# A change to a kernel

A Trainium2 kernel in Tile for eight cores. Each change is traced through the code before it is run; then its result is given, and at the end why.

## The kernel

This version passes the check below.

~~~python
import heapq
import math
import concourse.bass as bass
import concourse.tile as tile
from concourse import mybir
from concourse.masks import make_identity
F32 = mybir.dt.float32
BF16 = mybir.dt.bfloat16
ACT = mybir.ActivationFunctionType
ALU = mybir.AluOpType
AX = mybir.AxisListType
ALL = ("core_a", "core_b", "hbm")
GROUPS = [list(range(8))]
MAGIC = 12582912.0
SHIFT, BOUND = 50.0, 120.0
NB, S, SKV, DIM, CD, H, D, FF = 4, 100, 361, 512, 256, 16, 128, 2048
CH = [(0, 128), (128, 128), (256, 105)]
NBUF = {"k": 2, "s": 2, "a": 2, "m": 1, "w": 1}
def input_shard_spec():
    return {
        "x": (ALL, None, None),
        "ctx_1024": (ALL, None, None),
        "L0_ffn_w_gate": (ALL, None),
        "L0_ffn_w_up": (ALL, None),
        "L0_ffn_w_down": (None, ALL),
    }
def kernel(tc: tile.TileContext, ins: dict, outs: list) -> None:
    nc = tc.nc
    V, A, P, T, SY = nc.vector, nc.scalar, nc.gpsimd, nc.tensor, nc.sync
    x, ctx = ins["x"], ins["ctx_1024"]
    out = outs[0]
    with tc.sbuf_pool(name="pp", bufs=1) as pp, tc.psum_pool(name="psum", bufs=1) as ps:
        wpool = tc.sbuf_pool(name="wp", bufs=1)
        wp = wpool.__enter__()
        def bank(tag, shape, dt=F32):
            return ps.tile(shape, dt, tag=tag, name="ps_" + tag, bufs=NBUF[tag])
        A.preload_act_table_set("natural_log_exp_and_others")
        x_sb = pp.tile([S, NB, DIM], BF16, name="x_sb")
        wo = pp.tile([128, H, DIM], BF16, name="wo")
        gat = pp.tile([128, 8, 3072], BF16, name="gat")
        loc = wp.tile([128, 3072], BF16, name="loc")
        wq = pp.tile([128, 4, H * D], BF16, name="wq")
        wk = pp.tile([128, 2, H * D], BF16, name="wk")
        wv = pp.tile([128, 2, H * D], BF16, name="wv")
        ctxn = pp.tile([128, NB, 3, CD], BF16, name="ctxn")
        ctxTs = {}
        xnT = pp.tile([128, 4, NB, S], BF16, name="xnT")
        g2 = pp.tile([128, 2], BF16, name="g2")
        gs = pp.tile([128, 1], F32, name="gs")
        gg = pp.tile([128, 2], BF16, name="gg")
        tgx = pp.tile([128, 2], F32, name="tgx")
        ws = pp.tile([128, 3], F32, name="ws")
        idq = pp.tile([S, S], F32, name="idq")
        idq3 = pp.tile([S, S], F32, name="idq3")
        cst = pp.tile([128, 4], F32, name="cst")
        wgn = wp.tile([128, 2, DIM], BF16, name="wgn")
        wun = wp.tile([128, 2, DIM], BF16, name="wun")
        wdn = wp.tile([128, 4, 256], BF16, name="wdn")
        dens = pp.tile([S, 16, 4], F32, name="dens")
        gsf = pp.tile([128, 1], F32, name="gsf")
        gb = pp.tile([128, 1], F32, name="gb")
        bad = pp.tile([128, 1], F32, name="bad")
        okc = pp.tile([S, 8, 1], F32, name="okc")
        flag = pp.tile([1, 1], mybir.dt.int32, name="flag")
        mcx = pp.tile([S, NB], F32, name="mcx")
        x1 = pp.tile([S, NB, DIM], F32, name="x1")
        identf = pp.tile([128, 128], F32, name="identf")
        identb = pp.tile([128, 128], BF16, name="identb")
        make_identity(nc, identb[:])
        V.tensor_copy(identf[:], identb[:])
        wqv = ins["L0_xattn_Wq"][:, :].rearrange("(c p) n -> p c n", p=128)
        wkv = ins["L0_xattn_Wk"][:, :].rearrange("(c p) n -> p c n", p=128)
        wvv = ins["L0_xattn_Wv"][:, :].rearrange("(c p) n -> p c n", p=128)
        def ld_ctx(b, e):
            e.dma_start(out=ctxn[:, b, 0:2, :], in_=ctx[b, 0:256, :].rearrange("(j p) c -> p j c", p=128))
            e.dma_start(out=ctxn[0:105, b, 2, :], in_=ctx[b, 256:361, :])
        def ld_w(t, v, g):
            SY.dma_start(out=t[:, :, g * 512:(g + 1) * 512], in_=v[:, :, g * 512:(g + 1) * 512])
        A.dma_start(out=x_sb[:, 0, :], in_=x[0, :, :])
        ld_ctx(0, SY)
        ld_w(wk, wkv, 0)
        ld_w(wq, wqv, 0)
        P.dma_start(out=g2[:, 0:1], in_=ins["L0_xattn_gq"][:].rearrange("(p o) -> p o", o=1))
        P.dma_start(out=g2[:, 1:2], in_=ins["L0_xattn_gk"][:].rearrange("(p o) -> p o", o=1))
        P.dma_start(out=gg[:, 0:1], in_=ins["g_xattn"][:].rearrange("(p o) -> p o", p=1).broadcast_to([128, 1]))
        P.dma_start(out=gg[:, 1:2], in_=ins["g_ffn"][:].rearrange("(p o) -> p o", p=1).broadcast_to([128, 1]))
        ld_w(wk, wkv, 1)
        ld_w(wq, wqv, 1)
        SY.dma_start(out=x_sb[:, 1:4, :], in_=x[1:4, :, :].rearrange("b s d -> s b d"))
        ld_w(wv, wvv, 0)
        SY.dma_start(out=wgn[:], in_=ins["L0_ffn_w_gate"][:, :].rearrange("(j p) c -> p j c", p=128))
        SY.dma_start(out=wun[:], in_=ins["L0_ffn_w_up"][:, :].rearrange("(j p) c -> p j c", p=128))
        SY.dma_start(out=wdn[:], in_=ins["L0_ffn_w_down"][:, :].rearrange("(j p) c -> p j c", p=128))
        for g in range(2, 4):
            ld_w(wk, wkv, g)
            ld_w(wq, wqv, g)
            ld_w(wv, wvv, g - 1)
        ld_w(wv, wvv, 3)
        for b in range(1, NB):
            ld_ctx(b, SY)
        SY.dma_start(out=wo[:], in_=ins["L0_xattn_Wo"][:, :].rearrange("(h p) n -> p h n", p=128))
        onesb = pp.tile([128, 1], BF16, name="onesb")
        V.memset(onesb[:], 1.0)
        onesf = pp.tile([128, 128], F32, name="onesf")
        V.memset(onesf[:], 1.0 / (FF * DIM))
        magic = pp.tile([128, 1], F32, name="magic")
        V.memset(magic[:], MAGIC)
        kqs = []
        for i in range(6):
            t = pp.tile([128, 384], BF16, name=f"kq{i}")
            V.memset(t[:, SKV:384], 0.0)
            kqs.append(t)
        cur = [0]
        def cp(dst, src, e):
            if e == "x":
                e = "v" if cur[0] in hot else "a"
            if e == "a":
                A.activation(dst, src, ACT.Copy)
            else:
                V.tensor_copy(dst, src)
        hot = set()
        def rsqrt(dst, src, scale):
            A.activation(dst, src, ACT.Ln, scale=scale, bias=1e-5)
            A.activation(dst, dst, ACT.Exp, scale=-0.5)
        def ln1(b):
            st = pp.tile([S, 6], F32, name="st", bufs=2)
            mv = pp.tile([S, 2], F32, name="mv", bufs=2)
            rs = pp.tile([S, 1], F32, name="rs", bufs=2)
            V.bn_stats(st[:], x_sb[:, b, :])
            V.bn_aggr(mv[:], st[:])
            yield 0.3 if b == 0 else 1
            rsqrt(rs[:], mv[:, 1:2], 1.0)
            yield 0.4 if b == 0 else 1
            xn = pp.tile([S, DIM], BF16, name="xn", bufs=2)
            V.tensor_scalar(xn[:], x_sb[:, b, :], mv[:, 0:1], rs[:], op0=ALU.subtract, op1=ALU.mult)
            yield 0.4 if b == 0 else 1.7
            pt = bank("s", [128, 4, S], BF16)
            for c in range(4):
                T.transpose(pt[:, c, :], xn[:, c * 128:(c + 1) * 128], identb[:S, :S])
            A.activation(xnT[:, :, b, :], pt[:], ACT.Copy)
        def ctx_t(b):
            pt = bank("s", [128, 2, 384], BF16)
            for c in range(2):
                for (o, n) in CH:
                    T.transpose(pt[:, c, o:o + n], ctxn[:n, b, o // 128, c * 128:(c + 1) * 128], identb[:n, :n])
            ctxTs[b] = pp.tile([128, 2, 384], BF16, name="ctxT", bufs=2)
            cp(ctxTs[b][:, :, 0:SKV], pt[:, :, 0:SKV], "v" if b else "a")
        def bcast(dst, col, n=S):
            T.matmul(dst, col.broadcast_to([n, 128]), identb[:n, :n], start=True, stop=True)
        part = pp.tile([128, 3, 2], F32, name="part")
        parts = pp.tile([128, 8, 6], F32, name="parts")
        thr = pp.tile([128, 6], F32, name="thr")
        def wabs():
            for i, w in enumerate((wgn, wun, wdn)):
                for hf in range(2):
                    jk = wp.tile([128, 512], BF16, name="jk", bufs=1)
                    src = w[:].rearrange("p a b -> p (a b)")[:, hf * 512:(hf + 1) * 512]
                    if hf == 0:
                        A.activation(jk[:], src, ACT.Abs, accum_out=part[:, i, hf:hf + 1])
                    else:
                        V.tensor_reduce(part[:, i, hf:hf + 1], src, axis=AX.X, op=ALU.add, apply_absolute_value=True)
                    yield 0.5
            with tc.collective(replica_groups=GROUPS, shared_outs=[parts[:]], sems=1) as cc:
                (recv,) = cc.sems
                inc = cc.remote_dma_broadcast_einops(parts[:], part[:].rearrange("p f h -> p (f h)"), remote_sem=recv, repeat="R p f -> S p R f")
                cc.wait_inc(recv, inc, acquire=[parts[:]])
        def wquant():
            tot = pp.tile([128, 3], F32, name="tot")
            V.tensor_reduce(tot[:], parts[:].rearrange("p r (f h) -> p f r h", h=2), axis=AX.XY, op=ALU.add)
            pm = bank("w", [128, 3])
            T.matmul(pm[:], onesf[:], tot[:], start=True, stop=True)
            yield 0.3
            V.tensor_scalar(ws[:], pm[:], 1e-5, None, op0=ALU.max)
            V.tensor_scalar(thr[:, 0:3], ws[:], 0.5, None, op0=ALU.mult)
            V.tensor_scalar(thr[:, 3:6], ws[:], -0.5, None, op0=ALU.mult)
            V.tensor_scalar(cst[:, 0:1], ws[:, 0:1], 0.15, -1.0, op0=ALU.min, op1=ALU.mult)
            V.scalar_tensor_tensor(bad[:], ws[:, 0:1], 0.15, bad[:], op0=ALU.is_gt, op1=ALU.max)
            V.tensor_tensor(cst[:, 1:2], ws[:, 0:1], ws[:, 1:2], op=ALU.mult)
            V.tensor_scalar(cst[:, 2:3], ws[:, 2:3], 1.0 / 127.0, None, op0=ALU.mult)
            V.tensor_scalar(idq[:], identf[:S, :S], cst[:S, 1:2], 127.0, op0=ALU.mult, op1=ALU.mult)
            V.tensor_scalar(idq3[:], identf[:S, :S], ws[:S, 1:2], 127.0, op0=ALU.mult, op1=ALU.mult)
        def wquant_v(i, half):
            w = (wgn, wun, wdn)[i]
            if i < 2:
                src = w[:, half, :].rearrange("p (d e) -> p d e", d=4)
            else:
                src = w[:, :, half * 128:(half + 1) * 128]
            lo = wp.tile([128, 4, 128], BF16, name="lo", bufs=2)
            wt = wp.tile([128, 4, 128], BF16, name="wt", bufs=3)
            V.tensor_scalar(lo[:], src, thr[:, 3 + i:4 + i], None, op0=ALU.is_lt)
            V.scalar_tensor_tensor(wt[:], src, thr[:, i:i + 1], lo[:], op0=ALU.is_gt, op1=ALU.subtract)
            yield 1.1
            pt = bank("s", [128, 4, 128], BF16)
            for d in range(4):
                T.transpose(pt[:, d, :], wt[:, d, :], identb[:])
            if i < 2:
                dst = loc[:, i * 1024:(i + 1) * 1024].rearrange("p (d e) -> p d e", d=4)[:, :, half * 128:(half + 1) * 128]
            else:
                dst = loc[:, 2048 + half * 512:2048 + (half + 1) * 512].rearrange("p (d e) -> p d e", d=4)
            cp(dst, pt[:], "av"[half])
        def wgather():
            with tc.collective(replica_groups=GROUPS, shared_outs=[gat[:]], sems=1) as cc:
                (recv,) = cc.sems
                inc = cc.remote_dma_broadcast_einops(gat[:], loc[:], remote_sem=recv, repeat="R p f -> S p R f")
                cc.wait_inc(recv, inc, acquire=[gat[:]])
        U = [{} for _ in range(16)]
        oTs = {}
        def q_mm(u):
            b, g = u // 4, u % 4
            pq = bank("a", [128, 4, S])
            for hl in range(4):
                h = g * 4 + hl
                for c in range(4):
                    T.matmul(pq[:, hl, :], wq[:, c, h * D:(h + 1) * D], xnT[:, c, b, :], start=c == 0, stop=c == 3)
            qb = pp.tile([128, 4, S], BF16, name="qb", bufs=3)
            cp(qb[:], pq[:], "a")
            U[u]["qb"] = qb
            yield 1.2
            q2 = pp.tile([128, 4, S], BF16, name="q2", bufs=2)
            V.tensor_tensor(q2[:], qb[:], qb[:], op=ALU.mult)
            U[u]["qb"], U[u]["q2"] = qb, q2
        def norms(u):
            m = U[u]["m"]
            for hl in range(4):
                T.matmul(m[:S, 12 + hl:13 + hl], U[u]["q2"][:, hl, :], onesb[:], start=True, stop=True)
            rk = pp.tile([128, 12], F32, name="rk", bufs=3)
            rf = pp.tile([S, 4], F32, name="rf", bufs=2)
            rq = pp.tile([S, 4], BF16, name="rq", bufs=2)
            A.activation(rf[:], m[:S, 12:16], ACT.Ln, scale=1.0 / D, bias=1e-5)
            A.activation(rk[:], m[:, 0:12], ACT.Ln, scale=1.0 / D, bias=1e-5)
            A.activation(rq[:], rf[:], ACT.Exp, scale=-0.5)
            A.activation(rk[:], rk[:], ACT.Exp, scale=-0.5)
            U[u]["rk"], U[u]["rq"] = rk, rq
        def q_norm(u, gs=gs):
            qb, rq = U[u]["qb"], U[u]["rq"]
            pb = bank("a", [128, 4, S])
            for hl in range(4):
                bcast(pb[:, hl, :], rq[:, hl:hl + 1])
            qn = pp.tile([128, 4, S], BF16, name="qn", bufs=2)
            V.scalar_tensor_tensor(qn[:], qb[:], gs[:], pb[:], op0=ALU.mult, op1=ALU.mult)
            U[u]["qn"] = qn
        def k_mm(u, hl):
            b, g = u // 4, u % 4
            h = g * 4 + hl
            if hl == 0:
                U[u]["kts"], U[u]["kqs"] = [], []
                U[u]["m"] = bank("m", [128, 20])
            pk = bank("k", [128, SKV])
            for c in range(2):
                T.matmul(pk[:], wk[:, c, h * D:(h + 1) * D], ctxTs[b][:, c, 0:SKV], start=c == 0, stop=c == 1)
            kt = pp.tile([128, SKV], BF16, name="kt", bufs=13)
            V.tensor_copy(kt[:], pk[:])
            kq = kqs[(u * 4 + hl) % 6]
            if hl == 0:
                A.activation(kq[:, 0:SKV], pk[:], ACT.Square)
            else:
                e = V if hl == 3 and cur[0] not in hot else P
                e.tensor_tensor(kq[:, 0:SKV], kt[:], kt[:], op=ALU.mult)
            U[u]["kts"].append(kt)
            U[u]["kqs"].append(kq)
        def k_ss(u, hl):
            for j in range(3):
                T.matmul(U[u]["m"][:, hl * 3 + j:hl * 3 + j + 1], U[u]["kqs"][hl][:, j * 128:(j + 1) * 128], onesb[:], start=True, stop=True)
        def score(u, hl, safe=False):
            kts, rk, qn = U[u]["kts"], U[u]["rk"], U[u]["qn"]
            if hl == 0:
                U[u]["pT"] = pp.tile([128, 3, 4, S], BF16, name="pT", bufs=2)
            pT = U[u]["pT"]
            sc = bank("s", [128, 3, S])
            for j, (o, n) in enumerate(CH):
                T.matmul(sc[:n, j, :], kts[hl][:, o:o + n], qn[:, hl, :], start=True, stop=True)
            if safe:
                sf = fp.tile([128, 4, S], F32, name="hs", bufs=2)
                pr = bank("w", [S, SKV])
                for j, (o, n) in enumerate(CH):
                    V.tensor_scalar(sf[:n, j, :], sc[:n, j, :], rk[:n, hl * 3 + j:hl * 3 + j + 1], None, op0=ALU.mult)
                    T.transpose(pr[:, o:o + n], sf[:n, j, :], identf[:n, :n])
                top = fp.tile([S, 1], F32, name="top", bufs=2)
                V.tensor_reduce(top[:], pr[:], axis=AX.X, op=ALU.max)
                pb = bank("w", [128, S])
                T.matmul(pb[:], top[:].broadcast_to([S, 128]), identf[:S, :S], start=True, stop=True)
                for j, (o, n) in enumerate(CH):
                    V.tensor_tensor(sf[:n, j, :], sf[:n, j, :], pb[:n, :], op=ALU.subtract)
                    A.activation(pT[:n, j, hl, :], sf[:n, j, :], ACT.Exp)
                return
            for j, (o, n) in enumerate(CH):
                A.activation(pT[:n, j, hl, :], sc[:n, j, :], ACT.Exp, scale=rk[:n, hl * 3 + j:hl * 3 + j + 1], bias=-SHIFT)
        def den(u):
            pT = U[u]["pT"]
            sm = pp.tile([128, 4, S], BF16, name="sm", bufs=2)
            e = P if u < 15 else V
            e.tensor_tensor(sm[:], pT[:, 0], pT[:, 1], op=ALU.add)
            e.tensor_tensor(sm[0:105], sm[0:105], pT[0:105, 2], op=ALU.add)
            U[u]["sm"] = sm
        def den_mm(u):
            sm = U[u]["sm"]
            m = U[u + 3].get("m") if u + 3 < 16 else None
            if m is None:
                m = bank("m", [128, 20])
            for hl in range(4):
                T.matmul(m[:S, 16 + hl:17 + hl], sm[:, hl, :], onesb[:], start=True, stop=True)
            V.tensor_scalar(dens[:, u, :], m[:S, 16:20], 1e-35, None, op0=ALU.max)
            rd = pp.tile([S, 4], BF16, name="rd", bufs=2)
            with nc.allow_low_precision("bf16 multiplier of a bf16 matmul"):
                V.reciprocal(rd[:], dens[:, u, :])
            U[u]["rd"] = rd
        def check_range():
            ok = pp.tile([S, 64], F32, name="ok")
            okn = pp.tile([S, 1], F32, name="okn")
            V.tensor_scalar(ok[:], dens[:].rearrange("p u h -> p (u h)"), 1e-30, None, op0=ALU.is_ge)
            V.tensor_reduce(okn[:], ok[:], axis=AX.X, op=ALU.add)
            with tc.collective(replica_groups=GROUPS, shared_outs=[okc[:]], sems=1) as cc:
                (recv,) = cc.sems
                inc = cc.remote_dma_broadcast_einops(okc[:], okn[:], remote_sem=recv, repeat="R p f -> S p R f")
                cc.wait_inc(recv, inc, acquire=[okc[:]])
            yield 3
            pf = bank("m", [1, 8])
            T.matmul(pf[:], onesf[:S, 0:1], okc[:, :, 0], start=True, stop=True)
            cnt = pp.tile([1, 1], F32, name="cnt")
            V.tensor_reduce(cnt[:], pf[:], axis=AX.X, op=ALU.add)
            V.scalar_tensor_tensor(flag[:], cnt[:], (8 * S * 64 - 0.5) / (FF * DIM), bad[0:1, :], op0=ALU.is_lt, op1=ALU.max)
        def pv(u, c):
            b, pT = u // 4, U[u]["pT"]
            if c == 0:
                U[u]["am"] = pp.tile([128, 2, 4, S], BF16, name="am", bufs=2)
            pa = bank("a", [128, 4, S])
            for j, (o, n) in enumerate(CH):
                T.matmul(pa[:], ctxn[:n, b, j, c * 128:(c + 1) * 128], pT[:n, j, :, :], start=j == 0, stop=j == 2)
            cp(U[u]["am"][:, c], pa[:], "x" if c == 0 else "a")
        def den_b(u):
            pb = bank("a", [128, 4, S])
            for hl in range(4):
                bcast(pb[:, hl, :], U[u]["rd"][:, hl:hl + 1])
            rb = pp.tile([128, 4, S], BF16, name="rb", bufs=2)
            A.activation(rb[:], pb[:], ACT.Copy)
            U[u]["rb"] = rb
        def o_mm(u):
            b, g = u // 4, u % 4
            po = bank("a", [128, 4, S])
            for hl in range(4):
                h = g * 4 + hl
                for c in range(2):
                    T.matmul(po[:, hl, :], wv[:, c, h * D:(h + 1) * D], U[u]["am"][:, c, hl, :], start=c == 0, stop=c == 1)
            if g == 0:
                oTs[b] = pp.tile([128, H, S], BF16, name="oT", bufs=2)
            V.tensor_tensor(oTs[b][:, g * 4:g * 4 + 4, :], po[:], U[u]["rb"][:], op=ALU.mult)
        F = [{} for _ in range(NB)]
        def wo_mm(b, i):
            if i == 0:
                F[b]["pw"] = bank("w", [S, DIM])
            pw = F[b]["pw"]
            for h in range(4 * i, 4 * i + 4):
                T.matmul(pw[:], oTs[b][:, h, :], wo[:, h, :], start=h == 0, stop=h == H - 1)
        def ln2(b):
            dl = (1.25, 1, 0.8, 0.5) if b < 3 else (0.55, 0.6, 0.4, 0)
            pw = F[b]["pw"]
            V.scalar_tensor_tensor(x1[:, b, :], pw[:], tgx[:S, 0:1], x_sb[:, b, :], op0=ALU.mult, op1=ALU.add)
            st = pp.tile([S, 6], F32, name="st2", bufs=2)
            mv = pp.tile([S, 2], F32, name="mv2", bufs=2)
            rs = pp.tile([S, 1], F32, name="rs2", bufs=2)
            V.bn_stats(st[:], x1[:, b, :])
            V.bn_aggr(mv[:], st[:])
            yield dl[0]
            rsqrt(rs[:], mv[:, 1:2], 1.0)
            y = fp.tile([S, DIM], F32, name="y", bufs=2)
            V.tensor_scalar(y[:], x1[:, b, :], mv[:, 0:1], None, op0=ALU.subtract)
            mx = pp.tile([S, 1], F32, name="mx", bufs=2)
            V.tensor_reduce(mx[:], y[:], axis=AX.X, op=ALU.max, apply_absolute_value=True)
            yield dl[1]
            V.tensor_scalar(mcx[:, b:b + 1], mx[:], rs[:], 1e-5, op0=ALU.mult, op1=ALU.max)
            r = pp.tile([S, 1], F32, name="r", bufs=2)
            V.reciprocal(r[:], mcx[:, b:b + 1])
            V.tensor_scalar(r[:], r[:], 127.0, rs[:], op0=ALU.mult, op1=ALU.mult)
            yield dl[3]
            yf = y
            A.activation(yf[:], y[:], ACT.Identity, scale=r[:], bias=magic[:S])
            yield dl[2]
            xq = fp.tile([S, DIM], BF16, name="xq", bufs=2)
            V.tensor_scalar(xq[:], yf[:], MAGIC + 127.0, MAGIC, op0=ALU.min, op1=ALU.subtract)
            V.tensor_scalar(xq[:], xq[:], mcx[:, b:b + 1], 1.0 / 127.0, op0=ALU.mult, op1=ALU.mult)
            F[b]["xq"] = xq
        def xq_t(b):
            xq = F[b]["xq"]
            px = bank("s", [128, 4, S], BF16)
            for c in range(4):
                T.transpose(px[:, c, :], xq[:, c * 128:(c + 1) * 128], identb[:S, :S])
            xqT = fp.tile([128, 4, S], BF16, name="xqT", bufs=2)
            A.activation(xqT[:], px[:], ACT.Copy)
            F[b]["xqT"] = xqT
            F[b]["ht"] = fp.tile([128, 16, S], F32, name="ht", bufs=2)
            F[b]["m4"] = fp.tile([128, 4, S], F32, name="m4", bufs=2)
        def gate_up(b, f0, tag, silu):
            xqT, ht = F[b]["xqT"], F[b]["ht"]
            pg = bank(tag, [128, 2, 2, S])
            for w in range(2):
                for i in range(2):
                    for d in range(4):
                        o = w * 1024 + d * 256 + i * 128
                        T.matmul(pg[:, w, i, :], gat[:, f0 // 2, o:o + 128], xqT[:, d, :], start=d == 0, stop=d == 3)
            sg = fp.tile([128, 2, S], F32, name="sg", bufs=3)
            if silu:
                A.activation(sg[:], pg[:, 0], ACT.Silu, scale=ws[:, 0:1])
                yield 0.25
                V.tensor_tensor(ht[:, f0:f0 + 2, :], sg[:], pg[:, 1], op=ALU.mult)
                yield 0.3
            else:
                up = fp.tile([128, 2, S], F32, name="up", bufs=3)
                cp(up[:], pg[:, 1], "av"[f0 // 2 % 2] if b < 2 else "a")
                A.activation(sg[:], pg[:, 0], ACT.Exp, scale=cst[:, 0:1])
                yield 0.4
                V.tensor_tensor(up[:], up[:], pg[:, 0], op=ALU.mult)
                A.activation(sg[:], sg[:], ACT.Ln, bias=1.0)
                yield 0.15
                A.activation(sg[:], sg[:], ACT.Exp, scale=-1.0)
                yield 0.3
                V.tensor_tensor(ht[:, f0:f0 + 2, :], sg[:], up[:], op=ALU.mult)
                yield 0.6
            m4 = F[b]["m4"]
            if f0 in (2, 6, 10):
                V.tensor_reduce(m4[:, f0 // 4, :], ht[:, f0 - 2:f0 + 2, :].rearrange("p f t -> p t f"), axis=AX.X, op=ALU.max, apply_absolute_value=True)
            if f0 == 12:
                V.tensor_reduce(m4[:, 3, :], ht[:, 12:14, :].rearrange("p f t -> p t f"), axis=AX.X, op=ALU.max, apply_absolute_value=True)
                V.tensor_tensor(m4[:, 0:2, :], m4[:, 0:2, :], m4[:, 2:4, :], op=ALU.max)
                V.tensor_tensor(m4[:, 0, :], m4[:, 0, :], m4[:, 1, :], op=ALU.max)
            if f0 == 14:
                V.tensor_reduce(m4[:, 2, :], ht[:, 14:16, :].rearrange("p f t -> p t f"), axis=AX.X, op=ALU.max, apply_absolute_value=True)
        def quant(b, full=False):
            pt = bank("s", [S, 2, 128])
            T.transpose(pt[:, 0, :], F[b]["m4"][:, 0, :], identf[:])
            T.transpose(pt[:, 1, :], F[b]["m4"][:, 2, :], identf[:])
            mh = pp.tile([S, 1], F32, name="mh", bufs=2)
            wsc = ws[:S, 1:2] if full else cst[:S, 1:2]
            V.tensor_reduce(mh[:], pt[:], axis=AX.XY, op=ALU.max)
            V.tensor_scalar(mh[:], mh[:], wsc, 1e-5, op0=ALU.mult, op1=ALU.max)
            rr = pp.tile([S, 1], F32, name="rr", bufs=2)
            V.reciprocal(rr[:], mh[:])
            F[b]["rr"], F[b]["mh"] = rr, mh
        def quant_b(b, dl=1.0, full=False):
            ht, mh = F[b]["ht"], F[b]["mh"]
            pb = bank("s", [128, 1, S])
            T.matmul(pb[:, 0, :], F[b]["rr"][:].broadcast_to([S, 128]), (idq3 if full else idq)[:], start=True, stop=True)
            so = pp.tile([S, 1], F32, name="so", bufs=2)
            V.tensor_scalar(so[:], mh[:], cst[:S, 2:3], tgx[:S, 1:2], op0=ALU.mult, op1=ALU.mult)
            F[b]["so"] = so
            rb = pb
            hq = fp.tile([128, 16, S], BF16, name="hq", bufs=1)
            F[b]["hq"] = hq
            for f in range(0, 16, 4):
                yield dl
                hs = fp.tile([128, 4, S], F32, name="hs", bufs=2)
                V.tensor_tensor(hs[:], ht[:, f:f + 4, :], rb[:].broadcast_to([128, 4, S]), op=ALU.mult)
                V.tensor_scalar(hq[:, f:f + 4, :], hs[:], MAGIC, MAGIC, op0=ALU.add, op1=ALU.subtract)
        def down(b, i):
            if i == 0:
                F[b]["po"] = bank("w", [S, DIM])
            po, hq = F[b]["po"], F[b]["hq"]
            for f in range(4 * i, 4 * i + 4):
                o = 2048 + (f % 2) * 512
                T.matmul(po[:], hq[:, f, :], gat[:, f // 2, o:o + 512], start=f == 0, stop=f == 15)
        def out_b(b):
            po, so = F[b]["po"], F[b]["so"]
            ob = fp.tile([S, DIM], BF16, name="ob", bufs=2)
            V.scalar_tensor_tensor(ob[:], po[:], so[:], x1[:, b, :], op0=ALU.mult, op1=ALU.add)
            F[b]["ob"] = ob
        def send(b):
            ob = F[b]["ob"]
            ev = fp.tile([S, 8, DIM], BF16, name="ev", bufs=1)
            with tc.collective(replica_groups=GROUPS, shared_outs=[ev[:]], sems=1) as cc:
                (recv,) = cc.sems
                inc = cc.remote_dma_broadcast_einops(ev[:], ob[:], remote_sem=recv, repeat="R p f -> S p R f")
                cc.wait_inc(recv, inc, acquire=[ev[:]])
            SY.dma_start(out=out[:, :, :].rearrange("(r b) s d -> b s r d", r=8)[b], in_=ev[:])
        ET = mybir.EngineType
        fp, fpool = None, []
        plan, plan_n = [], []
        def at(t, *fs):
            for f in fs:
                heapq.heappush(plan, (t, len(plan_n), f))
                plan_n.append(0)
        def run():
            while plan:
                t, _, f = heapq.heappop(plan)
                cur[0] = math.floor(t)
                g = f() if callable(f) else f
                if g is not None:
                    d = next(g, None)
                    if d is not None:
                        at(t + d, g)
        def open_fp():
            nonlocal fp
            wpool.__exit__(None, None, None)
            fpool.append(tc.sbuf_pool(name="fp", bufs=1, reuse_waits="tile"))
            fp = fpool[0].__enter__()
        for u in range(16):
            t = 4 * u
            for hl in range(4):
                at(t + hl, lambda u=u, hl=hl: score(u, hl))
                at(t - 8 + hl + 0.2, lambda u=u, hl=hl: k_mm(u, hl))
                at(t - 6 + hl + 0.8, lambda u=u, hl=hl: k_ss(u, hl))
            at(t - 8 + 0.5 if u else -4.5, lambda u=u: q_mm(u))
            at(t - 3 + 0.85, lambda u=u: norms(u))
            at(t - 2 + 0.5, lambda u=u: q_norm(u))
            o = (3.9, 5.5, 6.1, 6.25, 8.1, 9.1) if u < 15 else (4.5, 4.55, 4.85, 5, 5.45, 5.6)
            at(t + o[0], lambda u=u: den(u))
            at(t + o[1], lambda u=u: pv(u, 0))
            at(t + o[2], lambda u=u: pv(u, 1))
            at(t + o[3], lambda u=u: den_mm(u))
            at(t + o[4], lambda u=u: den_b(u))
            at(t + o[5], lambda u=u: o_mm(u))
        for b in range(1, NB):
            at(16 * b - 13.9, lambda b=b: ln1(b))
            at(16 * b - 11, lambda b=b: ctx_t(b))
        at(-8.5, lambda: ctx_t(0))
        at(-8.4, lambda: ln1(0))
        at(-4, lambda: scalars())
        at(-1.5, wabs)
        at(6, wquant)
        for i in range(6):
            at(6.4 + i, lambda i=i: wquant_v(i // 2, i % 2))
        at(13.3, wgather)
        def scalars():
            V.scalar_tensor_tensor(gsf[:], g2[:, 0:1], 1.0 / math.sqrt(D), g2[:, 1:2], op0=ALU.mult, op1=ALU.mult)
            yield 0.3
            pg = bank("w", [128, 128])
            T.matmul(pg[:], gsf[:].broadcast_to([128, 128]), identf[:], start=True, stop=True)
            yield 0.3
            V.tensor_reduce(gb[:], pg[:], axis=AX.X, op=ALU.max, apply_absolute_value=True)
            V.tensor_scalar(bad[:], gb[:], 1.03 * D, BOUND, op0=ALU.mult, op1=ALU.is_gt)
            V.tensor_scalar(gb[:], gb[:], 1.03 * D / BOUND, 1.0, op0=ALU.mult, op1=ALU.max)
            V.reciprocal(gb[:], gb[:])
            V.tensor_scalar(gs[:], gsf[:], gb[:], None, op0=ALU.mult)
            V.tensor_scalar(tgx[:], gg[:], 40.0, None, op0=ALU.min)
            A.activation(tgx[:], tgx[:], ACT.Exp, scale=2.0)
            V.tensor_scalar(tgx[:], tgx[:], 1.0, None, op0=ALU.add)
            V.reciprocal(tgx[:], tgx[:])
            V.tensor_scalar(tgx[:], tgx[:], -2.0, 1.0, op0=ALU.mult, op1=ALU.add)
        def plan_ffn(b, wo_t, ln_t, gate_t, tags, quant_t, qb_t, down_t, dq=1.0):
            for i in range(4):
                at(wo_t[i], lambda i=i: wo_mm(b, i))
            at(wo_t[3] + 0.05, lambda: ln2(b))
            at(ln_t, lambda: xq_t(b))
            for i in range(8):
                at(gate_t[i], lambda i=i: gate_up(b, 2 * i, tags[i % len(tags)], b == 3))
                hot.update((int(gate_t[i]), int(gate_t[i]) + 1))
            at(quant_t, lambda: quant(b, b == 3))
            at(qb_t, lambda: quant_b(b, dq, b == 3))
            for i in range(4):
                at(down_t[i], lambda i=i: down(b, i))
            at(down_t[3] + 0.1, lambda: out_b(b))
            at(down_t[3] + 1.4, lambda: send(b))
        R = range
        for b in range(2):
            B0 = 16 * b + 22.3
            plan_ffn(b, [B0 + i for i in R(4)], B0 + 8, [B0 + 9 + i for i in R(8)], "kwkwkwkk", B0 + 18.6, B0 + 20, [B0 + 22 + i for i in R(4)], 0.8)
        plan_ffn(2, [54.3 + i for i in R(4)], 61.3, [61.6 + 0.42 * i for i in R(8)], "k", 66.15, 66.6, [67.4, 67.8, 68.2, 68.6], 0.38)
        plan_ffn(3, [64.01, 64.2, 65.5, 66.35], 69.3, [69.6 + 0.41 * i for i in R(8)], "ksa", 73.1, 73.6, [74.5, 74.9, 75.3, 75.7], 0.38)
        at(71.5, check_range)
        at(14, open_fp)
        with tc.manual_schedule(engines={ET.PE, ET.Activation, ET.DVE}):
            run()
            redo = nc.values_load(flag[0:1, 0:1], min_val=0, max_val=1)
        fpool[0].__exit__(None, None, None)
        def now(f, *a):
            for _ in f(*a) or ():
                pass
        with tc.If(redo != 0):
            with tc.sbuf_pool(name="fp2", bufs=1) as fp:
                cur[0] = -1
                for b in range(NB):
                    now(ctx_t, b)
                    for u in range(4 * b, 4 * b + 4):
                        for v in range(u, 16):
                            U[v].clear()
                        now(q_mm, u)
                        for hl in range(4):
                            now(k_mm, u, hl)
                        for hl in range(4):
                            now(k_ss, u, hl)
                        now(norms, u)
                        now(q_norm, u, gsf)
                        for hl in range(4):
                            now(score, u, hl, True)
                        now(den, u)
                        now(den_mm, u)
                        for c in range(2):
                            now(pv, u, c)
                        now(den_b, u)
                        now(o_mm, u)
                    for i in range(4):
                        now(wo_mm, b, i)
                    now(ln2, b)
                    now(xq_t, b)
                    for i in range(8):
                        now(gate_up, b, 2 * i, "k", True)
                    now(quant, b, True)
                    now(quant_b, b, 0, True)
                    for i in range(4):
                        now(down, b, i)
                    now(out_b, b)
                    now(send, b)
~~~

## The check

Each version is built for the chip and then run in the instruction-level simulator with its race detector on. The run must end, and the outputs must be finite and agree with the reference within bounds. A version can fail by a data race, a semaphore race, a deadlock, NaN or inf, wrong values, a read of memory that it has not written, or a refusal by the build. The simulator fills memory that was never written with NaN and refuses most reads of bytes that still belong to an earlier tile. Tile gives a tile its slot at its first write; tiles of one tag take their slots in the order in which the code first writes them, while other ready work may be reordered; a deadlock over slots is found when the kernel is built. The race detector takes semaphore waits and drains, with what follows from them, as order. Queue order serves between TensorE's matmuls and transposes, except in the row-tile case below; on another engine it does not order a compute instruction's write after an earlier compute instruction's read, whatever the distance. It also counts as data races, when nothing orders them, two engines on one PSUM bank and 32-partition quadrant, reads included; two matmuls from different row tiles of one tiling mode into one bank and quadrant; and two Pool instructions in which different Q7 cores both read or both write the same 16 partitions, the cores being counted from each operand's start partition. A wait on an engine's compute instruction covers its earlier compute instructions. Most reads of SBUF or PSUM bytes last written under another tensor's name are refused, padding included.

## Change 1, to the kernel above

~~~diff
--- before.py
+++ after.py
@@ -76,29 +76,32 @@
             e.dma_start(out=ctxn[0:105, b, 2, :], in_=ctx[b, 256:361, :])
         def ld_w(t, v, g):
             SY.dma_start(out=t[:, :, g * 512:(g + 1) * 512], in_=v[:, :, g * 512:(g + 1) * 512])
+        ld_ctx(0, SY)
         A.dma_start(out=x_sb[:, 0, :], in_=x[0, :, :])
-        ld_ctx(0, SY)
         ld_w(wk, wkv, 0)
         ld_w(wq, wqv, 0)
-        P.dma_start(out=g2[:, 0:1], in_=ins["L0_xattn_gq"][:].rearrange("(p o) -> p o", o=1))
-        P.dma_start(out=g2[:, 1:2], in_=ins["L0_xattn_gk"][:].rearrange("(p o) -> p o", o=1))
-        P.dma_start(out=gg[:, 0:1], in_=ins["g_xattn"][:].rearrange("(p o) -> p o", p=1).broadcast_to([128, 1]))
-        P.dma_start(out=gg[:, 1:2], in_=ins["g_ffn"][:].rearrange("(p o) -> p o", p=1).broadcast_to([128, 1]))
+        A.dma_start(out=g2[:, 0:1], in_=ins["L0_xattn_gq"][:].rearrange("(p o) -> p o", o=1))
+        A.dma_start(out=g2[:, 1:2], in_=ins["L0_xattn_gk"][:].rearrange("(p o) -> p o", o=1))
         ld_w(wk, wkv, 1)
         ld_w(wq, wqv, 1)
-        SY.dma_start(out=x_sb[:, 1:4, :], in_=x[1:4, :, :].rearrange("b s d -> s b d"))
         ld_w(wv, wvv, 0)
-        SY.dma_start(out=wgn[:], in_=ins["L0_ffn_w_gate"][:, :].rearrange("(j p) c -> p j c", p=128))
-        SY.dma_start(out=wun[:], in_=ins["L0_ffn_w_up"][:, :].rearrange("(j p) c -> p j c", p=128))
-        SY.dma_start(out=wdn[:], in_=ins["L0_ffn_w_down"][:, :].rearrange("(j p) c -> p j c", p=128))
         for g in range(2, 4):
             ld_w(wk, wkv, g)
             ld_w(wq, wqv, g)
             ld_w(wv, wvv, g - 1)
+        SY.dma_start(out=x_sb[:, 1:4, :], in_=x[1:4, :, :].rearrange("b s d -> s b d"))
+        ld_ctx(1, SY)
         ld_w(wv, wvv, 3)
-        for b in range(1, NB):
+        SY.dma_start(out=wgn[:], in_=ins["L0_ffn_w_gate"][:, :].rearrange("(j p) c -> p j c", p=128))
+        SY.dma_start(out=wun[:], in_=ins["L0_ffn_w_up"][:, :].rearrange("(j p) c -> p j c", p=128))
+        SY.dma_start(out=wdn[:], in_=ins["L0_ffn_w_down"][:, :].rearrange("(j p) c -> p j c", p=128))
+        for b in range(2, NB):
             ld_ctx(b, SY)
+        P.dma_start(out=gg[:, 0:1], in_=ins["g_xattn"][:].rearrange("(p o) -> p o", p=1).broadcast_to([128, 1]))
+        P.dma_start(out=gg[:, 1:2], in_=ins["g_ffn"][:].rearrange("(p o) -> p o", p=1).broadcast_to([128, 1]))
         SY.dma_start(out=wo[:], in_=ins["L0_xattn_Wo"][:, :].rearrange("(h p) n -> p h n", p=128))
+        zero = wp.tile([128, 384], BF16, name="zero")
+        V.memset(zero[:], 0.0)
         onesb = pp.tile([128, 1], BF16, name="onesb")
         V.memset(onesb[:], 1.0)
         onesf = pp.tile([128, 128], F32, name="onesf")
@@ -111,6 +114,10 @@
             V.memset(t[:, SKV:384], 0.0)
             kqs.append(t)
         cur = [0]
+        def warm(n, cols=384):
+            pd = bank("w", [128, 384])
+            for _ in range(n):
+                T.matmul(pd[:, :cols], zero[:, 0:128], zero[:, :cols], start=True, stop=True)
         def cp(dst, src, e):
             if e == "x":
                 e = "v" if cur[0] in hot else "a"
@@ -128,12 +135,12 @@
             rs = pp.tile([S, 1], F32, name="rs", bufs=2)
             V.bn_stats(st[:], x_sb[:, b, :])
             V.bn_aggr(mv[:], st[:])
-            yield 0.3 if b == 0 else 1
+            yield 0.2 if b == 0 else 1
             rsqrt(rs[:], mv[:, 1:2], 1.0)
-            yield 0.4 if b == 0 else 1
+            yield 0.2 if b == 0 else 1
             xn = pp.tile([S, DIM], BF16, name="xn", bufs=2)
             V.tensor_scalar(xn[:], x_sb[:, b, :], mv[:, 0:1], rs[:], op0=ALU.subtract, op1=ALU.mult)
-            yield 0.4 if b == 0 else 1.7
+            yield 1.5 if b == 0 else 1.7
             pt = bank("s", [128, 4, S], BF16)
             for c in range(4):
                 T.transpose(pt[:, c, :], xn[:, c * 128:(c + 1) * 128], identb[:S, :S])
@@ -189,7 +196,7 @@
             wt = wp.tile([128, 4, 128], BF16, name="wt", bufs=3)
             V.tensor_scalar(lo[:], src, thr[:, 3 + i:4 + i], None, op0=ALU.is_lt)
             V.scalar_tensor_tensor(wt[:], src, thr[:, i:i + 1], lo[:], op0=ALU.is_gt, op1=ALU.subtract)
-            yield 1.1
+            yield 1.6
             pt = bank("s", [128, 4, 128], BF16)
             for d in range(4):
                 T.transpose(pt[:, d, :], wt[:, d, :], identb[:])
@@ -215,7 +222,7 @@
             qb = pp.tile([128, 4, S], BF16, name="qb", bufs=3)
             cp(qb[:], pq[:], "a")
             U[u]["qb"] = qb
-            yield 1.2
+            yield 1.2 if u else 0.3
             q2 = pp.tile([128, 4, S], BF16, name="q2", bufs=2)
             V.tensor_tensor(q2[:], qb[:], qb[:], op=ALU.mult)
             U[u]["qb"], U[u]["q2"] = qb, q2
@@ -249,15 +256,22 @@
             for c in range(2):
                 T.matmul(pk[:], wk[:, c, h * D:(h + 1) * D], ctxTs[b][:, c, 0:SKV], start=c == 0, stop=c == 1)
             kt = pp.tile([128, SKV], BF16, name="kt", bufs=13)
-            V.tensor_copy(kt[:], pk[:])
             kq = kqs[(u * 4 + hl) % 6]
-            if hl == 0:
+            U[u]["kts"].append(kt)
+            U[u]["kqs"].append(kq)
+            cp(kt[:], pk[:], "va"[hl % 2] if u < 2 else "v")
+            if u < 2:
+                if hl == 3:
+                    A.activation(kq[:, 0:SKV], kt[:], ACT.Square)
+                else:
+                    e = P if hl == 1 else V
+                    e.tensor_tensor(kq[:, 0:SKV], kt[:], kt[:], op=ALU.mult)
+            elif hl == 0:
+                yield 0.35
                 A.activation(kq[:, 0:SKV], pk[:], ACT.Square)
             else:
                 e = V if hl == 3 and cur[0] not in hot else P
                 e.tensor_tensor(kq[:, 0:SKV], kt[:], kt[:], op=ALU.mult)
-            U[u]["kts"].append(kt)
-            U[u]["kqs"].append(kq)
         def k_ss(u, hl):
             for j in range(3):
                 T.matmul(U[u]["m"][:, hl * 3 + j:hl * 3 + j + 1], U[u]["kqs"][hl][:, j * 128:(j + 1) * 128], onesb[:], start=True, stop=True)
@@ -495,11 +509,11 @@
             t = 4 * u
             for hl in range(4):
                 at(t + hl, lambda u=u, hl=hl: score(u, hl))
-                at(t - 8 + hl + 0.2, lambda u=u, hl=hl: k_mm(u, hl))
-                at(t - 6 + hl + 0.8, lambda u=u, hl=hl: k_ss(u, hl))
-            at(t - 8 + 0.5 if u else -4.5, lambda u=u: q_mm(u))
-            at(t - 3 + 0.85, lambda u=u: norms(u))
-            at(t - 2 + 0.5, lambda u=u: q_norm(u))
+                at((-8.3, -6)[u] + 0.3 * hl if u < 2 else t - 8 + hl + 0.2, lambda u=u, hl=hl: k_mm(u, hl))
+                at((-6.6, -4)[u] + 0.1 * hl if u < 2 else t - 6 + hl + 0.8, lambda u=u, hl=hl: k_ss(u, hl))
+            at((-6.25, -3.5)[u] if u < 2 else t - 5.2 if u < 4 else t - 7.5, lambda u=u: q_mm(u))
+            at(t - 3 + 0.85 if u else -5.5, lambda u=u: norms(u))
+            at(t - 2 + 0.5 if u else -5, lambda u=u: q_norm(u))
             o = (3.9, 5.5, 6.1, 6.25, 8.1, 9.1) if u < 15 else (4.5, 4.55, 4.85, 5, 5.45, 5.6)
             at(t + o[0], lambda u=u: den(u))
             at(t + o[1], lambda u=u: pv(u, 0))
@@ -508,16 +522,19 @@
             at(t + o[4], lambda u=u: den_b(u))
             at(t + o[5], lambda u=u: o_mm(u))
         for b in range(1, NB):
-            at(16 * b - 13.9, lambda b=b: ln1(b))
-            at(16 * b - 11, lambda b=b: ctx_t(b))
-        at(-8.5, lambda: ctx_t(0))
-        at(-8.4, lambda: ln1(0))
-        at(-4, lambda: scalars())
-        at(-1.5, wabs)
-        at(6, wquant)
+            at(16 * b - (13.9 if b > 1 else 11.6), lambda b=b: ln1(b))
+            at(16 * b - (11 if b > 1 else 9.8), lambda b=b: ctx_t(b))
+        at(-9.5, lambda: warm(8))
+        at(-9, lambda: ctx_t(0))
+        at(-8.9, lambda: ln1(0))
+        at(-6.95, lambda: warm(3))
+        at(-5.52, lambda: warm(2))
+        at(-7.2, lambda: scalars())
+        at(7.5, wabs)
+        at(13, wquant)
         for i in range(6):
-            at(6.4 + i, lambda i=i: wquant_v(i // 2, i % 2))
-        at(13.3, wgather)
+            at(13.4 + 0.8 * i, lambda i=i: wquant_v(i // 2, i % 2))
+        at(20.2, wgather)
         def scalars():
             V.scalar_tensor_tensor(gsf[:], g2[:, 0:1], 1.0 / math.sqrt(D), g2[:, 1:2], op0=ALU.mult, op1=ALU.mult)
             yield 0.3
@@ -529,6 +546,7 @@
             V.tensor_scalar(gb[:], gb[:], 1.03 * D / BOUND, 1.0, op0=ALU.mult, op1=ALU.max)
             V.reciprocal(gb[:], gb[:])
             V.tensor_scalar(gs[:], gsf[:], gb[:], None, op0=ALU.mult)
+            yield 17
             V.tensor_scalar(tgx[:], gg[:], 40.0, None, op0=ALU.min)
             A.activation(tgx[:], tgx[:], ACT.Exp, scale=2.0)
             V.tensor_scalar(tgx[:], tgx[:], 1.0, None, op0=ALU.add)
@@ -555,7 +573,7 @@
         plan_ffn(2, [54.3 + i for i in R(4)], 61.3, [61.6 + 0.42 * i for i in R(8)], "k", 66.15, 66.6, [67.4, 67.8, 68.2, 68.6], 0.38)
         plan_ffn(3, [64.01, 64.2, 65.5, 66.35], 69.3, [69.6 + 0.41 * i for i in R(8)], "ksa", 73.1, 73.6, [74.5, 74.9, 75.3, 75.7], 0.38)
         at(71.5, check_range)
-        at(14, open_fp)
+        at(20.6, open_fp)
         with tc.manual_schedule(engines={ET.PE, ET.Activation, ET.DVE}):
             run()
             redo = nc.values_load(flag[0:1, 0:1], min_val=0, max_val=1)
~~~

### Trace

1. Hunks in the diff's order:
- Load order: `ld_ctx(0, SY)` goes first. The `g2` loads go from `P` to `A`. `gg`, `x_sb[:, 1:4]`, `wgn/wun/wdn` and `ctxn[1]` move later. `zero` [128,384] BF16 in `wp` is new.
- `warm`: matmuls into `bank("w", [128, 384])`.
- `ln1`, `wquant_v` and `q_mm` get new delays.
- `k_mm`: becomes a generator; copies and squares for `u < 2` are spread over engines; the `Square` for `hl == 0`, `u >= 2` is delayed by 0.35.
- Plan times of `k_mm`, `k_ss`, `q_mm`, `norms` and `q_norm` for early units.
- Times of `ln1(1)`, `ctx_t(1)`, `scalars`, `wabs`, `wquant`, `wquant_v` and `wgather`.
- `yield 17` in `scalars`; `open_fp` moves from 14 to 20.6.

2. DMA legality. `A.dma_start(out=g2[:, 0:1], ...)` now takes the hardware path, which the Trainium skill says cannot cast. Is the source BF16? The draw's name contains float32, but `x`, `ctx` and all weights already go from DRAM into BF16 tiles on `SY` or `A`. Those would be casts too if DRAM held fp32, so those inputs are BF16. The declaration of `L0_xattn_gq` is not printed; a different dtype for it alone is not indicated by anything printed. The remaining risk is small. Shape and access pattern are unchanged.

3. Moved loads. Each is still traced before `run()`, so every read follows its write in program order: `gg` before `tgx`, `ctxn[1]` before `ctx_t(1)`, `wgn` before `wabs`. Tile adds the waits.

4. `warm` and tag `w` (one buffer). `zero` is memset on V, 128 partitions, before any use. The operands are [128,128] and [128,384] BF16; the output is 1536 B of fp32, inside one bank. Can a `warm` tile fall between the write and read of another `w` tile? `warm` runs at -9.5, -6.95 and -5.52. `scalars` starts at -7.2, writes `pg` at -6.9 and reads it at -6.6, so -6.95 is before the write and -5.52 after the read. `pm` is written at 13 and read at 13.3; the next `w` user is `wo_mm` at 22.3. The `warm` tiles have no reader, but the next writer is TensorE again, where queue order serves, with a full-array row tile each time. Closed.

5. `k_mm` as a generator. `run()` does `next(g, None)`, so the first part executes at its planned time. For `u < 2` no yield is reached and the whole body runs. For `u = 2, hl = 0`: time 0.2 writes `pk` and `kt`; 0.55 does the `Square` into `kq`; `k_ss(2, 0)` reads at 2.8. The appends to `kts` and `kqs` come before the yield, so indices keep order. In the redo branch `now` exhausts the generator.

6. Tag `k` (two buffers) with the delayed `Square`. Could a third `k` tile be first written before the first is released? `k_mm(10, 0)` is at 32.2 and squares at 32.55; the gate at 32.3 uses `w`. `k_mm(11, 0)` is at 36.2 and the gate at 36.3 also uses `w`. Even with a gate on `k` at x.3, its tile would be the second, and the next `k_mm` comes at (x+1).2. The gates after 55.2 meet no `k_mm`. Closed.

7. `kqs`, six tiles, index `(4u+hl) % 6`. Unit 0 uses 0,1,2,3 at -8.3 to -7.4 and is read at -6.6 to -6.3. Unit 1 uses 4,5,0,1 at -6, -5.7, -5.4, -5.1, after those reads, and is read at -4 to -3.7. Unit 2 uses 2,3,4,5 from 0.2. Unit 3 uses 0 at 4.2. Columns 361:384 stay zero from the memset, since all writes go to `0:SKV`. Closed.

8. Engines for `u < 2`. `hl` 0 and 2: V copies and V multiplies. `hl` 1: A copies, P multiplies SBUF operands, with no PSUM operand for Pool. `hl` 3: A copies, A squares `kt`. The same-engine read after write on A and V needs a semaphore; Tile generates it from the tile accesses. Only one engine reads each `pk`, so no bank conflict arises there. For later `hl == 0`, V and A both read one bank, and Tile serializes such pairs.

9. Tag `m` (one buffer). `U[0]["m"]` is first written at -6.6 by `k_ss(0,0)`, gets columns 12:16 at -5.5 in `norms(0)` and is read there. `U[1]["m"]` is requested at -6 but gets its slot at its first write, -4, after that read. `norms(1)` reads at 1.85; `U[2]["m"]` is first written at 2.8 and read at 5.85. `den_mm(0)` at 6.25 writes `U[3]["m"]`, which exists since 4.2. Closed without a cycle.

10. Unit 0 chain. `ctx_t(0)` at -9 writes `ctxT`; `k_mm(0,0)` at -8.3 reads it. `ln1(0)`: -8.9, -8.7, -8.5, then the transposes and the copy into `xnT` at -7.0. `q_mm(0)` at -6.25 reads it, and `q2` is written at -5.95. `norms(0)` is at -5.5 and `q_norm(0)` at -5, with `gs` written at -6.6. `score(0,0)` is at 0. Every producer precedes its reader.

11. Slots of `qb`, `q2`, `qn`, `kt`.
- `qb` (3): made at -6.25, -3.5, 2.8, 6.8, 8.5, 12.5. The fourth needs `q_norm(0)` (-5), the fifth `q_norm(1)` (2.5), the sixth `q_norm(2)` (6.5).
- `q2` (2): -5.95, -2.3, 4.0, 8.0, 9.7. The third needs `norms(0)`; the fifth needs `norms(2)` (5.85).
- `qn` (2): -5, 2.5, 6.5; the third needs `score(0)`, ended at 3.
- `kt` (13): the fourteenth is at 5.2, after `score(0,0)` at 0.

All closed.

12. Batch 1. `ln1(1)` runs at 4.4, 5.4, 6.4 and 8.1; `q_mm(4)` reads `xnT[:, :, 1]` at 8.5. The margin is thin, 0.4, but the order is right. `ctx_t(1)` at 6.2 precedes `k_mm(4,0)` at 8.2. Each `s` tile is written and read inside one call, so two buffers suffice.

13. Ternary weights. `wabs` yields six times from 7.5 and sends at 10.5; `wquant` reads `parts` at 13, after `wait_inc`. `bad` is written at -6.6, before its update at 13.3. `thr` is ready at 13.3, before `wquant_v` at 13.4 to 17.4, whose second parts end at 19.0. `wt` has three slots: tile 3 at 15.8 needs tile 0, transposed at 15.0. `wgather` at 20.2 follows all writes to `loc`; `gate_up` first reads `gat` at 31.3. The collectives keep one order on all cores.

14. `open_fp` at 20.6 follows every first write into `wp`. The first `fp` tile, `y`, is written at 26.6, and with `reuse_waits="tile"` it waits only for the users of the old tiles on its own bytes. Does `loc`'s send finish without needing `fp`? It needs only the peers' `wgather`, which depends on nothing later. Closed.

15. Space. `wp` was 6144 + 3·2048 + 1024 + 2048 + 3072 = 18432 B and becomes 19200 B. `fp`, opened after `wp` closes, needs about 45 KB, so the peak is not raised by `zero`.

16. `yield 17` puts `tgx` at 10.4. Its first reader is `ln2(0)` at 25.35, then `quant_b`. Closed.

17. Forecast: no fault survives. The riskiest new access is unit 1's early reuse of `kqs` and `m`; it closes on `(-6.6, -4)[u] + 0.1 * hl` and `norms` at -5.5, which put unit 0's reads before unit 1's writes. The leftover doubt is the unprinted dtype of `g2`'s source.

Verdict before the run: it passes the check (chance of passing: 88 in 100).

### Result

The version passed the check.

## Why change 1 passed

A near version read memory that it had not written, or went out of bounds:

~~~text
concourse.bass_interp.WorkerFailure: Worker process crashed during simulation: 1 (exit code 1), 2 (exit code 1), 3 (exit code 1), 4 (exit code 1), 5 (exit code 1), 6 (exit code 1), 7 (exit code 1), 8 (exit code 1)
Worker 1 raised RuntimeError: Attempt to read data for sbuf tensor xnT_112 (id: 14) accessed memory that's uninitialized
(The other workers' errors are in this exception's `raised`, and on stderr.)
~~~

From that version to this one:

~~~diff
--- before.py
+++ after.py
@@ -523,5 +523,5 @@
             at(t + o[5], lambda u=u: o_mm(u))
         for b in range(1, NB):
-            at(16 * b - (13.9 if b > 1 else 10.4), lambda b=b: ln1(b))
+            at(16 * b - (13.9 if b > 1 else 11.6), lambda b=b: ln1(b))
             at(16 * b - (11 if b > 1 else 9.8), lambda b=b: ctx_t(b))
         at(-9.5, lambda: warm(8))
~~~

The deciding place is `xnT[:, :, 1, :]`. The heap in `run()` fixes the traced order, and Tile only adds waits for writes already traced.

- `ln1(1)` now starts at 16 - 11.6 = 4.4. Its unchanged yields of 1, 1 and 1.7 put the transposes and the copy into `xnT` at 8.1.
- `q_mm(4)` is planned at `t - 7.5` = 8.5 and reads `xnT[:, c, b, :]` with `b` = 1. The write comes first, by 0.4.

The near version started at 16 - 10.4 = 5.6, so the write fell at 9.3, after the read. No earlier write existed to wait for, and the simulator reported `xnT_112` read uninitialized. The message names the tensor but not the reader; by the plan it is `q_mm(4)`, the only read of batch 1's slice before 9.3. The rule comes from the code's plan and the message: a read traced before its only write takes unwritten memory.

In the kernel before the change, `ln1(1)` started at 2.1 and wrote at 5.8, also before `q_mm(4)` at 8.5.

The other early work keeps its order too. Unit 0's `kqs` reads at -6.6 to -6.3 precede unit 1's reuse at -5.4. `norms(0)` at -5.5 precedes unit 1's first write of `m` at -4.

On a chip. No chip run of this version is shown, and a pass in the simulator leaves that open.

The trace in hindsight. Step 12 decided it: it put the last part of `ln1(1)` at 8.1 and `q_mm(4)` at 8.5 and called the margin of 0.4 thin. The near version, with that write at 9.3, failed there. Recounted, two statements of the trace are false, and neither touches the result. Step 1 says that `ctxn[1]` moves later; in the diff `ld_ctx(1, SY)` moves ahead of `ld_w(wv, wvv, 3)` and of the `wgn`, `wun` and `wdn` loads. Step 12 says that each `s` tile is written and read inside one call; that holds for `ln1`, `ctx_t`, `score` and `wquant_v`, but `quant_b` reads its `s` tile after each of four yields, and `gate_up` of batch 3 reads its `s` tiles after a yield, both in code that the change leaves alone and long after batch 1's early work.

Step 17 named unit 1's reuse of `kqs` and `m` as the riskiest access; the near run shows that `xnT` was at least as exposed.

Step 2 guessed that `L0_xattn_gq` and `L0_xattn_gk` are BF16, since their declaration is not printed. The pass settles that the `A.dma_start` loads of `g2` are accepted, and with them the doubt left in step 17.

To carry over. When a plan of timed steps is shifted, add each generator's yields to its new start and compare its last write with the first planned reader of the same slice, here `xnT` for batch 1. Tile orders a read only after writes traced before it.
